# A change to a kernel

A Trainium2 kernel in raw Bass. Each change is traced through the code before it is run; then its result is given, and at the end why.

## The inputs

From the reference program:

~~~python
kernel_name = 'mk_perceiver_d1_seqx_r4_3e5853'
~~~

The reference program's inputs, by name, type and shape:

~~~text
x: float32 [16, 64, 256]
ctx_1024: float32 [16, 256, 256]
mask_BxS2_bk0: bool [16, 256]
L0_xattn_Wq: float32 [256, 256]
L0_xattn_Wkv: float32 [256, 512]
L0_xattn_Wproj: float32 [256, 256]
L0_xattn_bproj: float32 [256]
L0_attn_norm_w: float32 [256]
L0_attn_norm_b: float32 [256]
L0_attn_in_proj_w: float32 [1024, 256]
L0_attn_conv_w: float32 [512, 1, 4]
L0_attn_conv_b: float32 [512]
L0_attn_x_proj_w: float32 [33, 512]
L0_attn_dt_w: float32 [512, 1]
L0_attn_dt_b: float32 [512]
L0_attn_A_log: float32 [512, 16]
L0_attn_D_skip: float32 [512]
L0_attn_out_proj_w: float32 [256, 512]
L0_ffn_w_gate: float32 [1024, 256]
L0_ffn_w_up: float32 [1024, 256]
L0_ffn_w_down: float32 [256, 1024]
~~~

## The kernel

This version passes the check below. Parts that the changes do not touch are left out, as marked.

~~~python
from contextlib import ExitStack
import concourse.bass as bass
from concourse import mybir
ALU = mybir.AluOpType
ACT = mybir.ActivationFunctionType
AX = mybir.AxisListType.X
F32 = mybir.dt.float32
BF16 = mybir.dt.bfloat16
U8 = mybir.dt.uint8
P = 128
B, L, D = 16, 64, 256
LK = 256
H, HD = 16, 16
KD = D // P
NT = B * L // P
TK = 2 * LK
UNITS = 8
DI, DS, DC = 512, 16, 4
NC = DI // P
TG = 512
NG = B * L // TG
SG = TG // L
FI = 1024
NFI = FI // P
EPS = 1e-5
HUGE = 3.4028234663852886e38
QSCALE = HD ** -0.5
MAGIC = 12582912.0
VEC_CONVW, VEC_CONVB, VEC_DTW, VEC_DTB, VEC_D, VEC_ALOG, VEC_NW, VEC_NB = 0, 16, 20, 24, 28, 32, 96, 98
# ... lines 30 to 34 left out
NH, GT = 2, TG // P
HN = DS // NH
HU = 2 * HN * L
NHU = NG * NC * NH * GT
NSLOT = NG * NC * NH
RING_H, RING_X = 4, 5
LAG_ACC = 3
PE, ACTE, DVE, POOL, SP = "tensor", "scalar", "vector", "pool", "sync"
# ... lines 43 to 51 left out
class Tile:
    def __init__(self, i, c):
        self.i, self.c, self.par = i, c, c % 2
        self.t = i * 2 + c
        self.half = i + c // 2
    def step(self, n):
        return Tile(self.i, self.c + n)
def build(nc, x, ctx_t, mask, wq, wkv, wproj, bproj, vecs, cons, win, wall, wout, wg, wu, wd, out):
    with ExitStack() as ctx:
        def sb(name, shape, dt=F32):
            return ctx.enter_context(nc.sbuf_tensor(name, shape, dt))
        from_one = {e: [] for e in (PE, ACTE, DVE, POOL, SP)}
        def sem(name, by=None):
            s = ctx.enter_context(nc.semaphore(name))
            if by is not None:
                from_one[by].append(s)
            return s
# ... lines 69 to 71 left out
        identb = sb("identb", [P, P], BF16)
        eps = sb("eps", [P, 1])
        neg_half = sb("neg_half", [P, 1])
        resid = sb("resid", [P, NT, D])
# ... lines 76 to 103 left out
        wgq = sb("wgq", [P, KD, FI], BF16)
        wuq = sb("wuq", [P, KD, FI], BF16)
        wdq = sb("wdq", [P, NFI, D], BF16)
        wsum = sb("wsum", [P, 3])
        wmean = sb("wmean", [P, 3])
# ... lines 109 to 120 left out
        wkv_sb = first_use(22528, 1024).rearrange("p (k n) -> p k n", k=KD)
        wq_sb = first_use(23552, 512).rearrange("p (k n) -> p k n", k=KD)
        mask_sb = first_use(24064, 1024).bitcast(U8)
        xn1 = first_use(25088, 256)
        xn1t = first_use(25344, 256).rearrange("p (k t) -> p k t", k=KD)
        wproj_sb = first_use(25600, 512).rearrange("p (k n) -> p k n", k=KD)
# ... lines 127 to 130 left out
        h_sb = both[:, 20480:24576].rearrange("p (k n) -> p k n", k=RING_H)
        ut = both[:, 24576:26624].rearrange("p (i s d) -> p i s d", i=2, s=SG)
        f_h = [u_sb[:, k, 0:D] for k in range(2)]
        f_hi = [u_sb[:, k, D:2 * D] for k in range(2)]
# ... lines 135 to 149 stand in the diff
        def bank(k, n=1):
            return ps[:, 512 * k:512 * (k + n)]
        o_ps = bank(4)
        o_view = o_ps.rearrange("p (g r q) -> p g r q", g=4, r=2)
# ... lines 154 to 161 left out
        ln_stats = [sem(f"ln_stats{n}", DVE) for n in range(3)]
        ln_mv = [sem(f"ln_mv{n}", DVE) for n in range(3)]
        ln_ve = [sem(f"ln_ve{n}", POOL) for n in range(3)]
        ln_rstd = [sem(f"ln_rstd{n}", POOL) for n in range(3)]
        ln_out = [sem(f"ln_out{n}", DVE) for n in range(3)]
        xb_ready = sem("xb_ready", POOL)
        x1t_ready, x1t_sb = sem("x1t_ready", PE), sem("x1t_sb", ACTE)
        q_ready, q2_ready = sem("q_ready", PE), sem("q2_ready", DVE)
        k_ready = [sem("k_ready0", PE), sem("k_ready1", PE)]
        k_sb = [sem("k_sb0", ACTE), sem("k_sb1", DVE)]
        v_ready = [sem("v_ready0", PE), sem("v_ready1", PE)]
        v_in_sb = [sem("v_in_sb0", ACTE), sem("v_in_sb1", DVE)]
        maskf_ready = sem("maskf_ready", DVE)
        s_ready = sem("s_ready", PE)
        masked = sem("masked", DVE)
        expd = sem("expd", ACTE)
        rden_ready = sem("rden_ready", DVE)
        normed = sem("normed", POOL)
        pt_ready = sem("pt_ready", PE)
        pt_in_sb = [sem("pt_in_sb0", ACTE), sem("pt_in_sb1", DVE)]
        pv_done = sem("pv_done", PE)
        o_even_ready, att_ready = sem("o_even_ready", DVE), sem("att_ready", DVE)
        proj_ready, y1_ready = sem("proj_ready", PE), sem("y1_ready", DVE)
        resid_ready = sem("resid_ready", POOL)
        x3t_ready, xnt_ready = sem("x3t_ready", PE), sem("xnt_ready", ACTE)
        w_abs, w_sum, w_mean = sem("w_abs", ACTE), sem("w_sum"), sem("w_mean")
        w_inv, w_step = sem("w_inv"), sem("w_step")
        a_exp, a_ready = sem("a_exp"), sem("a_ready")
        inproj_ready, z_sb = sem("inproj_ready", PE), sem("z_sb", ACTE)
        conv_step, xc_ready = sem("conv_step", DVE), sem("xc_ready", ACTE)
        z_silu = sem("z_silu", ACTE)
        pr_ready, bsb_ready = sem("pr_ready", PE), sem("bsb_ready", ACTE)
        bounced, dt_loaded, delta_ready = sem("bounced"), sem("dt_loaded"), sem("delta_ready", ACTE)
        bt_ready, bt_sb, bd_ready = sem("bt_ready", PE), sem("bt_sb", DVE), sem("bd_ready", POOL)
        u_ready, ut_ready = sem("u_ready", POOL), sem("ut_ready", PE)
        ut_dve, ut_act = sem("ut_dve", DVE), sem("ut_act", ACTE)
        c_loaded = [sem(f"c_loaded{n}") for n in range(NH * GT)]
        da_zero, da_ready = sem("da_zero", POOL), sem("da_ready", ACTE)
        db_ready, h_ready = sem("db_ready", PE), sem("h_ready", DVE)
# ... lines 201 to 211 stand in the diff
        N_FIRST, N_LOADED, N_LOADED2 = 16 * 3, 16 * 5, 16 * 3
        N_CONSTS, N_LATE_CONSTS = 4, 4 + 1 + NC
        def count(n):
            return (max(n, 0) if isinstance(n, int) else n) + 1
        def start(eng, name):
            for s in from_one[name]:
                eng.sem_inc(s, 1)
        def lagged(tile, u, lag, first, fn, only=None):
            v = u - lag
            if v >= UNITS or v < 0 and first:
                return
            if only is None or v % UNITS in only:
                fn(tile if v >= 0 else tile.step(-1), v % UNITS)
        def over_tiles(eng, body):
            body(Tile(0, 0), True, False, None)
            for i in range((NT - 4) // 2):
                body(Tile(i, 1), False, False, None)
                body(Tile(i, 2), False, False, None)
            body(Tile(0, NT - 3), False, False, "sum")
            body(Tile(0, NT - 2), False, False, "round")
            body(Tile(0, NT - 1), False, True, None)
        class Half:
            def __init__(self, hu):
                self.hu, self.g, self.idx = hu, hu // (NC * NH * GT), hu // (NH * GT)
                self.c, self.nh, self.tt = self.idx % NC, hu // GT % NH, hu % GT
                self.slot = hu // GT
# ... lines 238 to 310 stand in the diff
            start(sp, SP)
            sp.dma_start(wkv_sb[:], wkv.rearrange("(k p) n -> p k n", p=P)).then_inc(loaded_kv, 16)
            def load_ctx(tile):
                sp.wait_ge(v_ready[1], count(tile.t - 1))
                sp.dma_start(ctx_sb[:, tile.par], ctx_t[bass.ds(tile.t, 1)].rearrange("a p k n -> (a p) k n")
                             ).then_inc(ctx_loaded[tile.par], 16)
            load_ctx(Tile(0, 0))
            sp.dma_start(mask_sb[:], mask).then_inc(loaded_mask, 16)
            sp.dma_start(resid[:, 1:], x[P:].rearrange("(t p) d -> p t d", p=P)).then_inc(loaded, 16)
            sp.dma_start(vec[:], vecs).then_inc(loaded, 16)
            load_ctx(Tile(0, 1))
# ... lines 322 to 324 left out
            for n, w in enumerate((wg, wu, wd)):
# ... lines 326 to 333 left out
            for g in range(NG):
# ... lines 335 to 337 left out
                sp.wait_ge(delta_ready, count(g * NC))
# ... lines 339 to 361 left out
        def _(pe):
            start(pe, PE)
            def scores(tile, u):
# ... lines 365 to 370 left out
                for bb in range(2):
                    for v in (u, u + 1):
                        rows = slice(32 * (v % 4), 32 * (v % 4) + 32)
                        mm = pe.matmul(bank(v % 2)[:, bb * LK:(bb + 1) * LK],
# ... lines 375 to 378 left out
            def turn_probs(tile, u):
                pe.wait_ge(normed, count(tile.t * 16 + (2 * u + 2)))
                pe.wait_ge(pt_in_sb[u % 2], count(tile.t * 4 + u // 2))
                for q in range(2):
                    for kt in range(2):
                        tr = pe.transpose(bank(2 + u % 2)[:, (q * 2 + kt) * P:(q * 2 + kt + 1) * P],
                                          sm[:, u, q * LK + kt * P:q * LK + (kt + 1) * P], ident)
                tr.then_inc(pt_ready, 1)
            def values(tile, u):
# ... lines 388 to 394 left out
                for bb in range(2):
                    for kt in range(2):
                        for j in range(4):
                            mm = pe.matmul(o_ps[32 * j:32 * j + 32, (hf * 2 + bb) * P:(hf * 2 + bb + 1) * P],
# ... lines 399 to 401 left out
            def keys(tile, hf):
# ... lines 403 to 407 left out
                for k in range(KD):
                    mm = pe.matmul(bank(6 - hf), wkv_sb[:, k, hf * P:(hf + 1) * P], ctx_sb[:, tile.par, k],
                                   start=k == 0, stop=k == KD - 1)
                mm.then_inc(k_ready[hf], 1)
            def queries_in(tile):
                pe.wait_ge(ln_out[0], count(tile.t + 1))
                pe.wait_ge(xnt_ready, count(tile.t * 2 - 4))
                for k in range(KD):
                    tr = pe.transpose(bank(7)[:, k * P:(k + 1) * P], xn1[:, k * P:(k + 1) * P], ident)
                tr.then_inc(x1t_ready, 1)
            def queries(tile):
                pe.wait_ge(x1t_sb, count(tile.t + 1))
                pe.wait_ge(k_sb[0], count(tile.t + 1))
                for hf in range(KD):
                    for k in range(KD):
                        mm = pe.matmul(bank(6)[:, hf * P:(hf + 1) * P], wq_sb[:, k, hf * P:(hf + 1) * P],
                                       xn1t[:, k], start=k == 0, stop=k == KD - 1)
                mm.then_inc(q_ready, 1)
            def vals(tile, bb):
# ... lines 427 to 430 left out
                for kt in range(2):
                    for k in range(KD):
                        mm = pe.matmul(bank(5 + bb)[:, kt * D:(kt + 1) * D],
# ... lines 434 to 522 left out
            def x_proj(g, c, k, free):
                pe.wait_ge(free[0], count(free[1]))
                pe.wait_ge(xc_ready, count(g * NC + c + 1))
                mm = pe.matmul(bank(k), wall_sb[:, c], xc[:, ring_x(g, c)], start=c == 0, stop=c == NC - 1)
                if c == NC - 1:
                    mm.then_inc(pr_ready, 1)
            def turn_b(g, k, free):
# ... lines 530 to 532 left out
                for s in range(SG):
                    for r in range(2):
                        out_v = bank(k)[L * r:L * (r + 1), 0:GT * DS].rearrange("p (t h s n) -> p t h s n", t=GT, h=NH, s=2)
                        mm = pe.matmul(out_v[:, s // 2, :, s % 2], bsb[:, s * L:(s + 1) * L], rows[:, :, r],
                                       start=True, stop=True)
                mm.then_inc(bt_ready, 1)
            def turn_u(i, half, k, free):
                pe.wait_ge(free[0], count(free[1]))
                pe.wait_ge(u_ready, count(i + 1))
                for s in range(4):
                    at = (half * 4 + s) * L
                    for r in range(2):
                        mm = pe.matmul(bank(k)[L * r:L * (r + 1), s * P:(s + 1) * P],
                                       u_sb[:, i % 2, at:at + L], ident, start=True, stop=True)
                mm.then_inc(ut_ready, 1)
            def seed(i):
# ... lines 549 to 556 left out
                for tt in range(GT):
                    mm = pe.matmul(bank(4 + i % 2)[:, tt * P:(tt + 1) * P],
# ... lines 559 to 561 left out
            def inflow(hu):
# ... lines 563 to 568 left out
                if e.idx in (2, 3):
                    pe.wait_ge(ut_act, count((e.idx - 2) * 2 + e.tt // 2 + 1))
                else:
                    pe.wait_ge(ut_dve, count((e.idx if e.idx < 2 else e.idx - 2) * 2 + e.tt // 2 + 1))
                pe.wait_ge(bd_ready, count(e.g * NH * GT + e.block + 1))
                for s in range(2):
                    for r in range(2):
                        out_v = bank(2 * (hu % 2) + r).rearrange("p (n s t) -> p n s t", s=2, t=L)
                        mm = pe.matmul(out_v[:, :, s], ut[L * r:L * (r + 1), e.idx % 2, 2 * e.tt + s],
                                       bd[L * r:L * (r + 1), e.nh, e.tt, s * HN // 2 * L:(s + 1) * HN // 2 * L],
                                       start=True, stop=True, skip_group_check=True)
                mm.then_inc(db_ready, 1)
            def accumulate(hu):
                e = Half(hu)
                pe.wait_ge(g_ready, count(hu + 1))
                for n in range(HN):
                    mm = pe.matmul(bank(4 + e.idx % 2)[:, e.tt * P:(e.tt + 1) * P], h_sb[:, hu % RING_H, n * P:(n + 1) * P], ident, start=False,
                                   stop=e.nh == NH - 1 and n == HN - 1, is_transpose=True, skip_group_check=True)
                mm.then_inc(y_acc, 1)
            def turn_gated(g, tt, k, free):
                pe.wait_ge(free[0], count(free[1]))
                pe.wait_ge(yz_ready, count(g * NC + NC))
                for c in range(NC):
                    tr = pe.transpose(bank(k)[:, c * P:(c + 1) * P], zst[:, g, tt, c * P:(c + 1) * P], ident)
                tr.then_inc(yzt_ready, 1)
            def out_proj(g, half, k, free):
                pe.wait_ge(free[0], count(free[1]))
                for tt in (2 * half, 2 * half + 1):
                    pe.wait_ge(yz_sb, count(g * GT + tt + 1))
                    for c in range(NC):
# ... lines 599 to 604 stand in the diff
            project(t7, False)
            turn_b(0, 3, (pt_in_sb[1], NT * 4))
            turn_u(0, 0, 6, (z_sb, NC))
# ... lines 608 to 610 left out
            for hu in range(NHU):
                inflow(hu)
                if hu >= LAG_ACC:
                    accumulate(hu - LAG_ACC)
                if hu == 4:
                    turn_u(1, 0, 6, (ut_dve, 1))
                if hu == 5:
                    turn_u(1, 1, 7, (ut_dve, 2))
                if hu == 7:
                    pe.wait_ge(ut_dve, count(3))
# ... lines 621 to 655 left out
                if hu == 40:
                    turn_u(6, 0, 7, (ut_dve, 7))
                    turn_u(6, 1, 6, (ut_dve, 8))
                if hu == 43:
                    turn_gated(0, 0, 7, (ut_dve, 9))
                    turn_gated(0, 1, 6, (ut_dve, 10))
                if hu == 44:
                    out_proj(0, 0, 7, (yz_sb, 1))
                if hu == 45:
                    turn_gated(0, 2, 6, (yz_sb, 2))
                if hu == 46:
                    turn_gated(0, 3, 7, (x2_ready, 2))
                if hu == 47:
                    out_proj(0, 1, 6, (yz_sb, 3))
                if hu == 49:
                    turn_u(7, 0, 7, (yz_sb, 4))
                if hu == 50:
# ... lines 673 to 681 stand in the diff
            act.dma_start(con[:], cons).then_inc(loaded_first, 16)
            act.dma_start(resid[:, 0], x[0:P]).then_inc(loaded_first, 16)
            act.dma_start(wq_sb[:], wq.rearrange("(k p) n -> p k n", p=P)).then_inc(loaded_first, 16)
            def copy_keys(tile):
                act.wait_ge(k_ready[0], count(tile.t + 1))
                act.wait_ge(s_ready, count(tile.t * 8 - 8))
                act.activation(kt_sb[:, tile.par, 0], bank(6), ACT.Copy).then_inc(k_sb[0], 1)
            def copy_vals(tile):
                act.wait_ge(v_ready[0], count(tile.t + 1))
                act.wait_ge(pv_done, count(tile.t * 2 - 2))
                act.activation(v_sb[:, tile.par, 0].rearrange("p k d -> p (k d)"), bank(5), ACT.Copy
                               ).then_inc(v_in_sb[0], 1)
            def copy_x1t(tile):
                act.wait_ge(x1t_ready, count(tile.t + 1))
                act.wait_ge(q_ready, count(tile.t))
                act.activation(xn1t[:].rearrange("p k t -> p (k t)"), bank(7)[:, 0:D], ACT.Copy).then_inc(x1t_sb, 1)
            def exps(tile, u):
                act.wait_ge(masked, count(tile.t * 16 + (2 * u + 2)))
                act.wait_ge(rden_ready, count(tile.t * 8 + (u - 7)))
                for q in range(2):
                    s = sm[:, u, q * LK:(q + 1) * LK]
                    act.activation(s, s, ACT.Exp, scale=-1.0, bias=negmax[:, u, q:q + 1],
                                   accum_out=den[:, u, q:q + 1]).then_inc(expd, 1)
# ... lines 705 to 709 left out
            def copy_xnt(tile, b=7):
                act.wait_ge(x3t_ready, count(tile.t + 1))
                for k in range(KD):
                    act.activation(xnt[:, k, bass.ds(tile.t * P, P)], bank(b)[:, k * P:(k + 1) * P], ACT.Identity,
                                   scale=vec[:, VEC_NW + k:VEC_NW + k + 1], bias=vec[:, VEC_NB + k:VEC_NB + k + 1]
                                   ).then_inc(xnt_ready, 1)
            def body(tile, first, last, weights):
                nxt, prev = tile.step(1), tile.step(-1)
# ... lines 718 to 757 left out
            def silu_gates(g):
                act.wait_ge(z_sb, count(g * NC + NC))
                gates = zst[:, g].rearrange("p t d -> p (t d)")
# ... lines 761 to 766 left out
            def softplus(g):
                act.wait_ge(dt_loaded, 16 * (g + 1))
                act.wait_ge(u_ready, count(g * NC))
                for c in range(NC):
                    act.activation(delta[:, ring_x(g, c)], dtb[:], ACT.Softplus,
                                   scale=vec[:, VEC_DTW + c:VEC_DTW + c + 1],
                                   bias=vec[:, VEC_DTB + c:VEC_DTB + c + 1]).then_inc(delta_ready, 1)
# ... lines 774 to 793 left out
            def copy_yz(g, tt, k):
                act.wait_ge(yzt_ready, count(g * GT + tt + 1))
                if g == 0 and tt < 2:
                    act.wait_ge(bt_ready, count(NG))
                    act.wait_ge(bounced, 16 * NG)
                    act.wait_ge(proj_ready, count(NT))
                else:
                    act.wait_ge(outproj_ready, count(g * GT + tt - 1))
                act.activation(yz[:, tt % 2], bank(k), ACT.Copy).then_inc(yz_sb, 1)
# ... lines 803 to 847 left out
            copy_yz(0, 0, 7)
            copy_yz(0, 1, 6)
            copy_yz(0, 2, 6)
# ... lines 851 to 879 stand in the diff
            dve.memset(ones[:], 1.0).then_inc(consts, 1)
            dve.memset(eps[:], EPS).then_inc(consts, 1)
            dve.memset(neg_half[:], -0.5).then_inc(consts, 1)
            dve.memset(bank(4), 0.0).then_inc(consts, 1)
            dve.wait_ge(loaded_first, N_FIRST)
            def ln_first(n, tile, src, src_sem, src_val):
                if src_sem is not None:
                    dve.wait_ge(src_sem, count(src_val))
                dve.wait_ge(ln_mv[n], count(tile.t))
                dve.bn_stats(stats[n][:], src).then_inc(ln_stats[n], 1)
# ... lines 890 to 897 left out
            def x_of(tile):
                return resid[:, bass.ds(tile.t, 1)].rearrange("p a d -> p (a d)")
# ... lines 900 to 902 left out
            def copy_keys(tile):
                dve.wait_ge(k_ready[1], count(tile.t + 1))
                dve.wait_ge(s_ready, count(tile.t * 8 - 8))
                dve.tensor_copy(kt_sb[:, tile.par, 1], bank(5)).then_inc(k_sb[1], 1)
# ... lines 907 to 961 left out
            def body(tile, first, last, weights):
                nxt, prev = tile.step(1), tile.step(-1)
# ... lines 964 to 1059 left out
            def scan(hu):
                e = Half(hu)
                if hu == 0:
                    dve.wait_ge(v_ready[1], count(NT))
                    dve.wait_ge(q_ready, count(NT))
                    dve.wait_ge(w_step, 9)
                dve.wait_ge(db_ready, count(hu + 1))
                dve.wait_ge(da_ready, count(HN * (e.slot + 1)))
                dve.wait_ge(y_acc, count(hu - RING_H + 1))
                dve.tensor_tensor_scan(h_sb[:, hu % RING_H], da[e.slot % 2][:, e.tt * HU:(e.tt + 1) * HU],
                                       bank(2 * (hu % 2), 2), 0.0, ALU.mult, ALU.add).then_inc(h_ready, 1)
            def gate(i):
                g, c = i // NC, i % NC
                dve.wait_ge(y_acc, count(NH * GT * (i + 1)))
                dve.wait_ge(z_silu, count(g + 1))
                gates = zst[:, g, :, c * P:(c + 1) * P]
                dve.tensor_tensor(gates, bank(4 + i % 2).rearrange("p (t d) -> p t d", t=GT), gates, ALU.mult
                                  ).then_inc(yz_ready, 1)
# ... lines 1078 to 1082 left out
            def copy_ut(i, half, k):
                dve.wait_ge(ut_ready, count(2 * i + half + 1))
                dve.wait_ge(db_ready, count(NH * GT * (i - 1)))
                dve.tensor_copy(ut[:, i % 2, half * 4:half * 4 + 4].rearrange("p s d -> p (s d)"), bank(k)
                                ).then_inc(ut_dve, 1)
            def add_scan(g, half):
                dve.wait_ge(resid_ready, count(NT))
# ... lines 1090 to 1158 stand in the diff
            dve.wait_ge(v_ready[1], count(NT))
            dve.wait_ge(q_ready, count(NT))
            dve.wait_ge(proj_ready, count(NT))
            copy_b(0, 3)
            copy_ut(0, 0, 6)
            copy_ut(0, 1, 7)
            for hu in range(NHU):
# ... lines 1166 to 1172 left out
                if hu in (9, 10, 13, 14):
                    c = (9, 10, 13, 14).index(hu)
# ... lines 1175 to 1188 left out
                if hu == 44:
                    add_scan(0, 0)
                if hu == 47:
                    add_scan(0, 1)
                if hu == 49:
# ... lines 1194 to 1216 stand in the diff
            def rstds(n, tile):
                pool.wait_ge(ln_mv[n], count(tile.t + 1))
                pool.tensor_tensor(vareps[n][:], meanvar[n][:, 1:2], eps[:], ALU.add).then_inc(ln_ve[n], 1)
                pool.wait_ge(ln_ve[n], count(tile.t + 1))
                pool.wait_ge(ln_out[n], count(tile.t))
                pool.tensor_tensor(rstd[n][:], vareps[n][:], neg_half[:], ALU.pow).then_inc(ln_rstd[n], 1)
            def x_of(tile):
                return resid[:, bass.ds(tile.t, 1)].rearrange("p a d -> p (a d)")
            def add_bias(tile):
                pool.wait_ge(ln_out[0], count(tile.t + 1))
                pool.tensor_tensor(x_of(tile), x_of(tile), bproj_sb[:], ALU.add).then_inc(xb_ready, 1)
            def normalise(tile, u):
                pool.wait_ge(rden_ready, count(tile.t * 8 + (u + 1)))
                pool.sem_inc(passed, 1)
                for q in range(2):
                    s = sm[:, u, q * LK:(q + 1) * LK]
                    pool.tensor_scalar(s, s, rden[:, u, q:q + 1], 1.0, ALU.mult, ALU.mult).then_inc(normed, 1)
            def body(tile, first, last, weights):
                nxt, prev = tile.step(1), tile.step(-1)
# ... lines 1236 to 1246 left out
            def pool_resid(tile):
                pool.wait_ge(ln_out[1], count(tile.t + 1))
                pool.tensor_tensor(x_of(tile), y1[:], z[:], ALU.add).then_inc(resid_ready, 1)
# ... lines 1250 to 1257 left out
            def spread_b(g, nh, tt):
                pool.wait_ge(bt_sb, count(g + 1))
                if g:
                    pool.wait_ge(db_ready, count((NC - 1) * NH * GT + nh * GT + tt + 1))
                pool.tensor_tensor(
                    bd[:, nh, tt].rearrange("p (n t) -> p n t", n=HN),
                    con[:, CON_M64:CON_M64 + L].unsqueeze(1).broadcast_to([P, HN, L]),
                    bt[:, tt, nh].unsqueeze(2).broadcast_to([P, HN, L]),
                    ALU.mult).then_inc(bd_ready, 1)
            def weigh(hu):
                e = Half(hu)
                pool.wait_ge(h_ready, count(hu + 1))
                pool.wait_ge(c_loaded[e.block], 16 * (e.g + 1))
                h = h_sb[:, hu % RING_H]
                pool.tensor_tensor(h, h, cb[:, e.nh, e.tt], ALU.mult).then_inc(g_ready, 1)
            def u_of(g, c):
                pool.wait_ge(delta_ready, count(g * NC + c + 1))
                pool.wait_ge(xc_ready, count(g * NC + c + 1))
# ... lines 1276 to 1287 stand in the diff
            for k in range(2):
                pool.memset(da[k].rearrange("p (s t) -> p s t", t=L)[:, :, 0:1], 0.0).then_inc(da_zero, 1)
            spread_b(0, 0, 0)
            rstds(1, t7)
            u_of(0, 0)
            spread_b(0, 0, 1)
            for hu in range(NHU):
# ... lines 1295 to 1299 left out
                    pool_resid(t7)
                if hu in (2, 5, 7):
                    u_of(0, (2, 5, 7).index(hu) + 1)
                if hu in (23, 24, 36, 39):
# ... lines 1304 to 1316 stand in the diff
    from concourse.bass_utils import run_bass_kernel_spmd
    a = {k: np.asarray(v) for k, v in inputs.items()}
    def per_partition(v):
        v = v.reshape(v.shape[0] // P, P, *v.shape[1:])
# ... lines 1321 to 1362 left out
~~~

## The check

Each version is built for the chip and then run in the instruction-level simulator with its race detector on. The run must end, and the outputs must be finite and agree with the reference within bounds. A version can fail by a data race, a semaphore race, a deadlock, NaN or inf, wrong values, a read of memory that it has not written, or a refusal by the build. The simulator fills memory that was never written with NaN and refuses most reads of bytes that still belong to an earlier tile.

## Change 1, to the kernel above

~~~diff
--- before.py
+++ after.py
@@ -135,15 +135,16 @@
         f_hqb = [dtb[:, P * k:P * (k + 1)].bitcast(BF16) for k in range(2)]
         f_hqtb = [dtb[:, P * (2 + k):P * (3 + k)].bitcast(BF16).rearrange("p (k t) -> p k t", k=KD)
                   for k in range(2)]
-        f_s = [sb(f"f_s{k}", [P, 16]) for k in range(2)]
+        f_s = [sb(f"f_s{t}", [P, 16]) for t in range(NT)]
         f_sg = [xc[:, 2 * k:2 * k + 2].rearrange("p a t -> p (a t)") for k in range(2)]
         f_gu = [zst[:, 0, 2 * k:2 * k + 2].rearrange("p a t -> p (a t)") for k in range(2)]
         f_gi = [delta[:, 2 * k:2 * k + 2].rearrange("p a t -> p (a t)") for k in range(2)]
         f_gqb = [bd[:, 0, k].bitcast(BF16) for k in range(2)]
         f_gqtb = [bd[:, 1, k].bitcast(BF16).rearrange("p (k t) -> p k t", k=NFI) for k in range(2)]
         f_o = [y1, z]
-        (C_ST, C_MV, C_VE, C_RS, C_M, C_CL, C_INV, C_SG, C_SU, C_M2) = (0, 6, 8, 9, 10, 11, 12, 13, 14, 15)
-        f_s2 = [sb(f"f_s2{k}", [P, 4]) for k in range(2)]
+        (C_ST, C_MV, C_VE, C_RS, C_M, C_CL, C_INV, C_SG, C_SU) = (0, 6, 8, 9, 10, 11, 12, 13, 14)
+        f_s2 = [sb(f"f_s2{t}", [P, 5]) for t in range(NT)]
+        C_M2, C_CL2, C_INV2, C_A, C_OUT = range(5)
         wq3 = [w[:].rearrange("p k n -> p (k n)") for w in (wgq, wuq, wdq)]
         wscratch = delta[:, 0:4].rearrange("p c t -> p (c t)")
         ps = ctx.enter_context(nc.psum_tensor("ps", [P, 8 * 512], F32))
@@ -201,11 +202,14 @@
         g_ready, y_seed, y_acc = sem("g_ready", POOL), sem("y_seed", PE), sem("y_acc", PE)
         yz_ready, yzt_ready, yz_sb = sem("yz_ready", DVE), sem("yzt_ready", PE), sem("yz_sb", ACTE)
         outproj_ready, x2_ready = sem("outproj_ready", PE), sem("x2_ready", DVE)
-        f_st, f_gu_ready = sem("f_st", DVE), sem("f_gu_ready", DVE)
-        f_dve, f_pool, f_hq = sem("f_dve", DVE), sem("f_pool", POOL), sem("f_hq", DVE)
+        f_st, f_ve, f_rs = sem("f_st", DVE), sem("f_ve", POOL), sem("f_rs", POOL)
+        f_xn, f_max, f_cl = sem("f_xn", POOL), sem("f_max", DVE), sem("f_cl", DVE)
+        f_inv, f_sgs = sem("f_inv", DVE), sem("f_sgs", DVE)
+        f_hi_ready, f_hq = sem("f_hi_ready", POOL), sem("f_hq", POOL)
         f_hqt, f_hqt_sb = sem("f_hqt", PE), sem("f_hqt_sb", ACTE)
         f_gate, f_up, f_silu = sem("f_gate", PE), sem("f_up", PE), sem("f_silu", ACTE)
-        f_dve2 = sem("f_dve2", DVE)
+        f_gu_ready, f_cl2, f_inv2 = sem("f_gu_ready", DVE), sem("f_cl2", DVE), sem("f_inv2", DVE)
+        f_a, f_os, f_gi_ready = sem("f_a", DVE), sem("f_os", DVE), sem("f_gi_ready", ACTE)
         f_gq, f_gqt, f_gqt_sb = sem("f_gq", DVE), sem("f_gqt", PE), sem("f_gqt_sb", ACTE)
         f_down, f_out = sem("f_down", PE), sem("f_out", DVE)
         stored = [sem("stored0", SP), sem("stored1", SP)]
@@ -238,73 +242,8 @@
                 self.block = self.nh * GT + self.tt
         def ring_x(g, c):
             return (g * NC + c) % RING_X
-        def over_ffn(eng, step, then=None):
-            step(Tile(0, 0), False, True, True)
-            if then is not None:
-                then()
-            for i in range((NT - 4) // 2):
-                step(Tile(i, 1), True, True, True)
-                step(Tile(i, 2), True, True, True)
-            step(Tile(0, NT - 3), True, True, True)
-            step(Tile(0, NT - 2), True, True, False)
-            step(Tile(0, NT - 1), True, False, False)
-        N_FD1, N_FD2 = 6, 5
-        def ffn_pe(pe, turn_gated, out_proj):
-            tb = bank(6).bitcast(BF16)
-            tb2 = bank(7).bitcast(BF16)
-            def inputs(tile, first=False):
-                k = tile.par
-                if first:
-                    pe.wait_ge(x2_ready, count(NT // NG))
-                pe.wait_ge(f_hq, count(tile.t + 1))
-                pe.wait_ge(f_hqt_sb, count(tile.t))
-                for j in range(KD):
-                    tr = pe.transpose(tb[:, j * P:(j + 1) * P], f_hqb[k][:, j * P:(j + 1) * P], identb[:])
-                tr.then_inc(f_hqt, 1)
-                pe.wait_ge(f_hqt_sb, count(tile.t + 1))
-                pe.wait_ge(f_silu, count(tile.t))
-                if first:
-                    pe.wait_ge(yz_ready, count(NG * NC))
-                for n in range(2):
-                    for j in range(KD):
-                        mm = pe.matmul(bank(4 + n), f_hqtb[k][:, j], wgq[:, j, n * 512:(n + 1) * 512],
-                                       start=j == 0, stop=j == KD - 1)
-                mm.then_inc(f_gate, 1)
-                pe.wait_ge(f_gu_ready, count(tile.t))
-                if first:
-                    pe.wait_ge(h_ready, count(NHU))
-                for n in range(2):
-                    for j in range(KD):
-                        mm = pe.matmul(bank(n), f_hqtb[k][:, j], wuq[:, j, n * 512:(n + 1) * 512],
-                                       start=j == 0, stop=j == KD - 1)
-                mm.then_inc(f_up, 1)
-            def activations(tile):
-                k = tile.par
-                pe.wait_ge(f_gq, count(tile.t + 1))
-                pe.wait_ge(f_gqt_sb, count(tile.t))
-                for j in range(NFI):
-                    tr = pe.transpose(tb2[:, j * P:(j + 1) * P], f_gqb[k][:, j * P:(j + 1) * P], identb[:])
-                tr.then_inc(f_gqt, 1)
-                pe.wait_ge(f_gqt_sb, count(tile.t + 1))
-                pe.wait_ge(f_out, count(tile.t - 1))
-                for j in range(NFI):
-                    mm = pe.matmul(bank(2 + k)[:, 0:D], f_gqtb[k][:, j], wdq[:, j], start=j == 0, stop=j == NFI - 1)
-                mm.then_inc(f_down, 1)
-            def step(tile, before, nxt, after):
-                if nxt:
-                    inputs(tile.step(1))
-                activations(tile)
-            pe.wait_ge(w_step, 9)
-            inputs(Tile(0, 0), True)
-            g = NG - 1
-            turn_gated(g, 0, 6, (f_hqt_sb, 1))
-            turn_gated(g, 1, 7, (yz_sb, g * GT))
-            out_proj(g, 0, 6, (yz_sb, g * GT + 1))
-            turn_gated(g, 2, 7, (yz_sb, g * GT + 2))
-            turn_gated(g, 3, 6, (x2_ready, g * GT + 2))
-            out_proj(g, 1, 7, (yz_sb, g * GT + 3))
-            pe.wait_ge(x2_ready, count(NT))
-            over_ffn(pe, step)
+        f_turn = [bank(4)[:, P * k:P * (k + 1)].bitcast(BF16) for k in range(2)]
+        f_down_ps = bank(4)[:, D:2 * D]
         block = ctx.enter_context(nc.Block())
         @block.sync
         def _(sp):
@@ -599,6 +538,49 @@
                         mm = pe.matmul(bank(k)[:, tt % 2 * D:(tt % 2 + 1) * D], yz[:, tt % 2, c * P:(c + 1) * P],
                                        wout_sb[:, c], start=c == 0, stop=c == NC - 1)
                     mm.then_inc(outproj_ready, 1)
+            def turn_input(t):
+                pe.wait_ge(f_hq, count(t + 1))
+                if t == 0:
+                    pe.wait_ge(yz_ready, count(NG * NC - 1))
+                pe.wait_ge(f_hqt_sb, count(t - 1))
+                for j in range(KD):
+                    tr = pe.transpose(f_turn[t % 2][:, j * P:(j + 1) * P], f_hqb[t % 2][:, j * P:(j + 1) * P], identb[:])
+                tr.then_inc(f_hqt, 1)
+            def gates(t):
+                if t == 0:
+                    pe.wait_ge(ut_dve, count(2 * (NG * NC - 2)))
+                pe.wait_ge(f_hqt_sb, count(t + 1))
+                pe.wait_ge(f_silu, count(t))
+                for n in range(2):
+                    for j in range(KD):
+                        mm = pe.matmul(bank(6 + n), f_hqtb[t % 2][:, j], wgq[:, j, n * 512:(n + 1) * 512],
+                                       start=j == 0, stop=j == KD - 1)
+                mm.then_inc(f_gate, 1)
+            def up(t):
+                if t == 0:
+                    pe.wait_ge(h_ready, count(NHU - 1))
+                pe.wait_ge(f_gu_ready, count(t))
+                for n in range(2):
+                    for j in range(KD):
+                        mm = pe.matmul(bank(n), f_hqtb[t % 2][:, j], wuq[:, j, n * 512:(n + 1) * 512],
+                                       start=j == 0, stop=j == KD - 1)
+                mm.then_inc(f_up, 1)
+            def activations(t):
+                if t == 0:
+                    pe.wait_ge(yz_ready, count(NG * NC))
+                pe.wait_ge(f_gq, count(t + 1))
+                pe.wait_ge(f_gqt_sb, count(t))
+                for j in range(NFI):
+                    tr = pe.transpose(bank(5).bitcast(BF16)[:, j * P:(j + 1) * P], f_gqb[t % 2][:, j * P:(j + 1) * P],
+                                      identb[:])
+                tr.then_inc(f_gqt, 1)
+            def down(t):
+                pe.wait_ge(f_gqt_sb, count(t + 1))
+                pe.wait_ge(f_out, count(t))
+                for j in range(NFI):
+                    mm = pe.matmul(f_down_ps, f_gqtb[t % 2][:, j], wdq[:, j], start=j == 0, stop=j == NFI - 1)
+                mm.then_inc(f_down, 1)
+            pe.wait_ge(w_step, 9)
             for c in range(NC):
                 x_proj(0, c, 5, (z_sb, NC - 1))
             pe.wait_ge(xnt_ready, count(NT * 2 - 2))
@@ -673,9 +655,41 @@
                     turn_u(7, 1, 6, (x2_ready, 4))
                 if hu % (NH * GT) == 5 and NH * GT <= hu < NHU - NH * GT:
                     seed(hu // (NH * GT) + 1)
-            for hu in range(NHU - LAG_ACC, NHU):
-                accumulate(hu)
-            ffn_pe(pe, turn_gated, out_proj)
+                if hu == NHU - 3:
+                    turn_input(0)
+                if hu == NHU - 2:
+                    gates(0)
+            accumulate(NHU - 3)
+            up(0)
+            turn_input(1)
+            accumulate(NHU - 2)
+            gates(1)
+            accumulate(NHU - 1)
+            up(1)
+            turn_gated(1, 0, 2, (h_ready, NHU))
+            activations(0)
+            turn_gated(1, 1, 2, (yz_sb, GT + 1))
+            turn_input(2)
+            out_proj(1, 0, 3, (h_ready, NHU))
+            down(0)
+            gates(2)
+            up(2)
+            turn_gated(1, 2, 2, (yz_sb, GT + 2))
+            activations(1)
+            turn_gated(1, 3, 2, (yz_sb, GT + 3))
+            turn_input(3)
+            out_proj(1, 1, 3, (x2_ready, GT + 2))
+            down(1)
+            gates(3)
+            for t in range(2, NT):
+                if t + 1 < NT:
+                    up(t + 1)
+                activations(t)
+                if t + 2 < NT:
+                    turn_input(t + 2)
+                down(t)
+                if t + 2 < NT:
+                    gates(t + 2)
         @block.scalar
         def _(act):
             start(act, ACTE)
@@ -851,29 +865,43 @@
             copy_yz(0, 3, 7)
             for sl in range(12, NSLOT):
                 slot(sl)
-            def inputs(tile):
-                k = tile.par
-                act.wait_ge(f_hqt, count(tile.t + 1))
-                act.wait_ge(f_up, count(tile.t - 1))
-                act.activation(f_hqtb[k].rearrange("p k t -> p (k t)"), bank(6).bitcast(BF16)[:, 0:D], ACT.Copy
+            def copy_input(t):
+                act.wait_ge(f_hqt, count(t + 1))
+                act.wait_ge(f_up, count(t - 1))
+                act.activation(f_hqtb[t % 2].rearrange("p k t -> p (k t)"), f_turn[t % 2], ACT.Copy
                                ).then_inc(f_hqt_sb, 1)
-                act.wait_ge(f_gate, count(tile.t + 1))
-                act.wait_ge(f_gu_ready, count(tile.t - 1))
-                act.activation(f_sg[k], bank(4, 2), ACT.Silu, scale=f_s[k][:, C_SG:C_SG + 1]).then_inc(f_silu, 1)
-            def step(tile, before, nxt, after):
-                if nxt:
-                    inputs(tile.step(1))
-                act.wait_ge(f_gqt, count(tile.t + 1))
-                act.wait_ge(f_down, count(tile.t - 1))
-                act.activation(f_gqtb[tile.par].rearrange("p k t -> p (k t)"), bank(7).bitcast(BF16)[:, 0:FI],
-                               ACT.Copy).then_inc(f_gqt_sb, 1)
+            def silu_gate(t):
+                act.wait_ge(f_gate, count(t + 1))
+                act.wait_ge(f_sgs, count(t + 1))
+                act.wait_ge(f_gu_ready, count(t - 1))
+                act.activation(f_sg[t % 2], bank(6, 2), ACT.Silu, scale=f_s[t][:, C_SG:C_SG + 1]).then_inc(f_silu, 1)
+            def round_inner(t):
+                act.wait_ge(f_a, count(t + 1))
+                act.wait_ge(f_gq, count(t - 1))
+                act.activation(f_gi[t % 2], f_gu[t % 2], ACT.Copy, scale=f_s2[t][:, C_A:C_A + 1], bias=MAGIC
+                               ).then_inc(f_gi_ready, 1)
+            def copy_inner(t):
+                act.wait_ge(f_gqt, count(t + 1))
+                act.wait_ge(f_down, count(t - 1))
+                act.activation(f_gqtb[t % 2].rearrange("p k t -> p (k t)"), bank(5).bitcast(BF16)[:, 0:FI], ACT.Copy
+                               ).then_inc(f_gqt_sb, 1)
             act.wait_ge(y_seed, count(NG * NC))
             act.wait_ge(u_ready, count(NG * NC))
+            copy_input(0)
+            silu_gate(0)
+            copy_input(1)
+            silu_gate(1)
             act.wait_ge(db_ready, count(NHU))
-            inputs(Tile(0, 0))
-            for tt, k in enumerate((6, 7, 7, 6)):
-                copy_yz(1, tt, k)
-            over_ffn(act, step)
+            for t in range(NT):
+                round_inner(t)
+                if t < 2:
+                    copy_yz(1, 2 * t, 2)
+                copy_inner(t)
+                if t < 2:
+                    copy_yz(1, 2 * t + 1, 2)
+                if t + 2 < NT:
+                    copy_input(t + 2)
+                    silu_gate(t + 2)
         @block.vector
         def _(dve):
             start(dve, DVE)
@@ -1090,69 +1118,57 @@
                 for tt in (2 * half, 2 * half + 1):
                     r = resid[:, g * GT + tt]
                     dve.wait_ge(outproj_ready, count(g * GT + 2 * half + 2))
-                    dve.tensor_tensor(r, bank((6 if half else 7) if g == 0 else (7 if half else 6))
+                    dve.tensor_tensor(r, bank((6 if half else 7) if g == 0 else 3)
                                       [:, tt % 2 * D:(tt % 2 + 1) * D], r, ALU.add).then_inc(x2_ready, 1)
-            def ffn_statistics(tile):
-                s = f_s[tile.par]
-                dve.wait_ge(f_dve, count(tile.t * N_FD1 - N_FD1))
-                dve.bn_stats(s[:, C_ST:C_ST + 6], x_of(tile)).then_inc(f_st, 1)
-                dve.wait_ge(f_st, count(tile.t * 2 + 1))
+            def input_row(t):
+                return resid[:, t]
+            def ffn_statistics(t):
+                s = f_s[t]
+                dve.wait_ge(x2_ready, count(t + 1))
+                dve.bn_stats(s[:, C_ST:C_ST + 6], input_row(t)).then_inc(f_st, 1)
+                dve.wait_ge(f_st, count(t * 2 + 1))
                 dve.sem_inc(passed, 1)
                 dve.bn_aggr(s[:, C_MV:C_MV + 2], s[:, C_ST:C_ST + 6]).then_inc(f_st, 1)
-            def inputs(tile):
-                k, s = tile.par, f_s[tile.par]
+            def input_scale(t):
+                s = f_s[t]
                 def col(c, n=1):
                     return s[:, c:c + n]
-                def done(j):
-                    return tile.t * N_FD1 + j
-                dve.wait_ge(f_pool, count(tile.t * 2 + 2))
-                dve.tensor_scalar(f_h[k], x_of(tile), col(C_MV), col(C_RS), ALU.subtract, ALU.mult).then_inc(f_dve, 1)
-                dve.wait_ge(f_dve, count(done(1)))
-                dve.tensor_reduce(col(C_M), f_h[k], AX, ALU.max, apply_absolute_value=True).then_inc(f_dve, 1)
-                dve.wait_ge(f_dve, count(done(2)))
-                dve.tensor_scalar(col(C_CL), col(C_M), EPS, 1.0 / 127.0, ALU.max, ALU.mult).then_inc(f_dve, 1)
-                dve.wait_ge(f_dve, count(done(3)))
-                dve.reciprocal(col(C_INV), col(C_CL)).then_inc(f_dve, 1)
-                dve.wait_ge(f_silu, count(tile.t - 1))
-                dve.tensor_scalar(col(C_SG, 2), wmean[:, 0:2], col(C_CL), None, ALU.mult).then_inc(f_dve, 1)
-                dve.wait_ge(f_dve, count(done(5)))
-                dve.tensor_scalar(f_hi[k], f_h[k], col(C_INV), MAGIC, ALU.mult, ALU.add).then_inc(f_dve, 1)
-                dve.wait_ge(f_dve, count(done(6)))
-                dve.wait_ge(f_hqt, count(tile.t - 1))
-                dve.tensor_scalar(f_hqb[k], f_hi[k], MAGIC, 127.0, ALU.subtract, ALU.min).then_inc(f_hq, 1)
-            def output(tile):
-                k = tile.par
-                dve.wait_ge(f_down, count(tile.t + 1))
-                dve.wait_ge(stored[k], count(tile.half * 16))
-                dve.scalar_tensor_tensor(f_o[k][:], bank(2 + k)[:, 0:D], f_s2[k][:, 3:4], x_of(tile), ALU.mult, ALU.add
-                                         ).then_inc(f_out, 1)
-            def step(tile, before, nxt, after):
-                k, s, s2 = tile.par, f_s[tile.par], f_s2[tile.par]
-                def done(j):
-                    return tile.t * N_FD2 + j
-                if nxt:
-                    inputs(tile.step(1))
-                dve.wait_ge(f_silu, count(tile.t + 1))
-                dve.wait_ge(f_up, count(tile.t + 1))
-                dve.scalar_tensor_tensor(f_gu[k], bank(0, 2), s[:, C_SU:C_SU + 1], f_sg[k], ALU.mult, ALU.mult
-                                         ).then_inc(f_gu_ready, 1)
-                if before:
-                    output(tile.step(-1))
-                dve.wait_ge(f_gu_ready, count(tile.t + 1))
-                dve.tensor_reduce(s2[:, 0:1], f_gu[k], AX, ALU.max, apply_absolute_value=True).then_inc(f_dve2, 1)
-                if after:
-                    ffn_statistics(tile.step(2))
-                dve.wait_ge(f_dve2, count(done(1)))
-                dve.tensor_scalar(s2[:, 1:2], s2[:, 0:1], EPS, 1.0 / 127.0, ALU.max, ALU.mult).then_inc(f_dve2, 1)
-                dve.wait_ge(f_dve2, count(done(2)))
-                dve.reciprocal(s2[:, 2:3], s2[:, 1:2]).then_inc(f_dve2, 1)
-                dve.wait_ge(f_out, count(tile.t - 1))
-                dve.tensor_tensor(s2[:, 3:4], s2[:, 1:2], wmean[:, 2:3], ALU.mult).then_inc(f_dve2, 1)
-                dve.wait_ge(f_dve2, count(done(4)))
-                dve.tensor_scalar(f_gi[k], f_gu[k], s2[:, 2:3], MAGIC, ALU.mult, ALU.add).then_inc(f_dve2, 1)
-                dve.wait_ge(f_dve2, count(done(5)))
-                dve.wait_ge(f_gqt, count(tile.t - 1))
-                dve.tensor_scalar(f_gqb[k], f_gi[k], MAGIC, 127.0, ALU.subtract, ALU.min).then_inc(f_gq, 1)
+                dve.wait_ge(f_xn, count(t + 1))
+                dve.tensor_reduce(col(C_M), f_h[t % 2], AX, ALU.max, apply_absolute_value=True).then_inc(f_max, 1)
+                dve.wait_ge(f_max, count(t + 1))
+                dve.tensor_scalar(col(C_CL), col(C_M), EPS, 1.0 / 127.0, ALU.max, ALU.mult).then_inc(f_cl, 1)
+                dve.wait_ge(f_cl, count(t + 1))
+                dve.reciprocal(col(C_INV), col(C_CL)).then_inc(f_inv, 1)
+                dve.tensor_scalar(col(C_SG, 2), wmean[:, 0:2], col(C_CL), None, ALU.mult).then_inc(f_sgs, 1)
+            def product(t):
+                dve.wait_ge(f_silu, count(t + 1))
+                dve.wait_ge(f_up, count(t + 1))
+                dve.wait_ge(f_gi_ready, count(t - 1))
+                dve.tensor_tensor_reduce(f_gu[t % 2], bank(0, 2), f_sg[t % 2], 1.0, 0.0, ALU.mult, ALU.abs_max,
+                                         f_s2[t][:, C_M2:C_M2 + 1]).then_inc(f_gu_ready, 1)
+            def inner_scale(t):
+                s2, up_scale = f_s2[t], f_s[t][:, C_SU:C_SU + 1]
+                def col(c):
+                    return s2[:, c:c + 1]
+                dve.wait_ge(f_gu_ready, count(t + 1))
+                dve.wait_ge(f_sgs, count(t + 1))
+                dve.tensor_scalar(col(C_CL2), col(C_M2), up_scale, EPS, ALU.mult, ALU.max).then_inc(f_cl2, 1)
+                dve.wait_ge(f_cl2, count(t + 1))
+                dve.reciprocal(col(C_INV2), col(C_CL2)).then_inc(f_inv2, 1)
+                dve.wait_ge(f_inv2, count(t + 1))
+                dve.tensor_scalar(col(C_A), col(C_INV2), up_scale, 127.0, ALU.mult, ALU.mult).then_inc(f_a, 1)
+                dve.tensor_scalar(col(C_OUT), col(C_CL2), wmean[:, 2:3], 1.0 / 127.0, ALU.mult, ALU.mult
+                                  ).then_inc(f_os, 1)
+            def inner_to_bf16(t):
+                dve.wait_ge(f_gi_ready, count(t + 1))
+                dve.wait_ge(f_gqt, count(t - 1))
+                dve.tensor_scalar(f_gqb[t % 2], f_gi[t % 2], MAGIC, 127.0, ALU.subtract, ALU.min).then_inc(f_gq, 1)
+            def output(t):
+                dve.wait_ge(f_down, count(t + 1))
+                dve.wait_ge(f_os, count(t + 1))
+                dve.wait_ge(stored[t % 2], count(t // 2 * 16))
+                dve.scalar_tensor_tensor(f_o[t % 2][:], f_down_ps, f_s2[t][:, C_OUT:C_OUT + 1], input_row(t),
+                                         ALU.mult, ALU.add).then_inc(f_out, 1)
             pick_heads(t7)
             add_proj(t7)
             dve.wait_ge(pv_done, count(NT * 2))
@@ -1194,23 +1210,27 @@
                     copy_ut(7, 0, 7)
                 if hu == 50:
                     copy_ut(7, 1, 6)
-                if hu == 51:
-                    dve.wait_ge(x2_ready, count(NT // NG))
-                    ffn_statistics(Tile(0, 0))
-                    ffn_statistics(Tile(0, 1))
-            def finish_scan():
-                add_scan(NG - 1, 0)
-                add_scan(NG - 1, 1)
-                dve.wait_ge(x2_ready, count(NT))
-            dve.wait_ge(ut_ready, count(2 * NG * NC))
-            inputs(Tile(0, 0))
-            gate(NG * NC - 1)
+                if hu in (51, 55, 60):
+                    ffn_statistics((51, 55, 60).index(hu))
+                if hu in (54, 58):
+                    input_scale((54, 58).index(hu))
             dve.wait_ge(yzt_ready, count(GT))
-            dve.wait_ge(yz_ready, count(NG * NC))
-            dve.wait_ge(db_ready, count(NHU))
-            dve.wait_ge(da_ready, count(HN * NSLOT))
-            over_ffn(dve, step, finish_scan)
-            output(Tile(0, NT - 1))
+            for t in range(NT):
+                product(t)
+                inner_scale(t)
+                if t + 2 < NT:
+                    input_scale(t + 2)
+                if t == 0:
+                    gate(NG * NC - 1)
+                    dve.wait_ge(db_ready, count(NHU))
+                else:
+                    output(t - 1)
+                inner_to_bf16(t)
+                if t in (1, 3):
+                    add_scan(NG - 1, t // 2)
+                if t + 3 < NT:
+                    ffn_statistics(t + 3)
+            output(NT - 1)
         @block.gpsimd
         def _(pool):
             start(pool, POOL)
@@ -1276,12 +1296,28 @@
                 pool.wait_ge(ut_ready, count(2 * (g * NC + c - 1)))
                 pool.tensor_tensor(u_sb[:, c % 2], delta[:, ring_x(g, c)], xc[:, ring_x(g, c)], ALU.mult
                                    ).then_inc(u_ready, 1)
-            def ffn_rstd(tile):
-                s = f_s[tile.par]
-                pool.wait_ge(f_st, count(tile.t * 2 + 2))
-                pool.tensor_tensor(s[:, C_VE:C_VE + 1], s[:, C_MV + 1:C_MV + 2], eps[:], ALU.add).then_inc(f_pool, 1)
-                pool.wait_ge(f_pool, count(tile.t * 2 + 1))
-                pool.tensor_tensor(s[:, C_RS:C_RS + 1], s[:, C_VE:C_VE + 1], neg_half[:], ALU.pow).then_inc(f_pool, 1)
+            def normal_input(t):
+                s = f_s[t]
+                pool.wait_ge(f_st, count(t * 2 + 2))
+                pool.tensor_tensor(s[:, C_VE:C_VE + 1], s[:, C_MV + 1:C_MV + 2], eps[:], ALU.add).then_inc(f_ve, 1)
+                pool.wait_ge(f_ve, count(t + 1))
+                pool.tensor_tensor(s[:, C_RS:C_RS + 1], s[:, C_VE:C_VE + 1], neg_half[:], ALU.pow).then_inc(f_rs, 1)
+                if t == 0:
+                    pool.wait_ge(ut_ready, count(2 * NG * NC))
+                pool.wait_ge(f_rs, count(t + 1))
+                pool.wait_ge(f_hi_ready, count(t - 1))
+                pool.tensor_scalar(f_h[t % 2], resid[:, t], s[:, C_MV:C_MV + 1], s[:, C_RS:C_RS + 1], ALU.subtract,
+                                   ALU.mult).then_inc(f_xn, 1)
+            def round_input(t):
+                pool.wait_ge(f_inv, count(t + 1))
+                pool.wait_ge(f_hq, count(t - 1))
+                pool.tensor_scalar(f_hi[t % 2], f_h[t % 2], f_s[t][:, C_INV:C_INV + 1], MAGIC, ALU.mult, ALU.add
+                                   ).then_inc(f_hi_ready, 1)
+                if t == 0:
+                    pool.wait_ge(delta_ready, count(NG * NC))
+                pool.wait_ge(f_hi_ready, count(t + 1))
+                pool.wait_ge(f_hqt, count(t - 1))
+                pool.tensor_scalar(f_hqb[t % 2], f_hi[t % 2], MAGIC, 127.0, ALU.subtract, ALU.min).then_inc(f_hq, 1)
             pool.wait_ge(s_ready, count(NT * 8))
             pool.wait_ge(pt_ready, count(NT * 8))
             pool.wait_ge(w_step, 9)
@@ -1304,13 +1340,13 @@
                     u_of(1, (23, 24, 36, 39).index(hu))
                 if 27 <= hu < 27 + NH * GT:
                     spread_b(1, (hu - 27) // GT, (hu - 27) % GT)
-                if hu == 52:
-                    ffn_rstd(Tile(0, 0))
-                    ffn_rstd(Tile(0, 1))
-            def step(tile, before, nxt, after):
-                if after:
-                    ffn_rstd(tile.step(2))
-            over_ffn(pool, step)
+                if hu in (52, 56):
+                    normal_input((52, 56).index(hu))
+                if hu in (55, 59):
+                    round_input((55, 59).index(hu))
+            for t in range(2, NT):
+                normal_input(t)
+                round_input(t)
 def kernel(**inputs):
     import numpy as np
     import concourse.bacc as bacc
~~~

### Trace

1. Hunks in order.
- Tiles: `f_s` and `f_s2` go from two copies to one per tile, with `f_s2` five wide.
- Semaphores: `f_dve`, `f_pool` and `f_dve2` are replaced by one semaphore per step.
- `over_ffn` and `ffn_pe` go. `f_turn` becomes two 128-word slots of bank 4 (words 0–255), and `f_down_ps` becomes words 256–511 of bank 4.
- PE: `turn_input` (bank 4), `gates` (6, 7), `up` (0, 1), `activations` (5), `down` (4), interleaved with the scan tail. `turn_gated(1, …)` moves to bank 2 and `out_proj(1, …)` to bank 3.
- ACT: `copy_input`, `silu_gate`, `round_inner`, `copy_inner`.
- DVE: `tensor_tensor_reduce`, new scales, `output`, and a new loop.
- Pool: `normal_input` and `round_input`.

2. Space and shapes. `f_s` grows by 6·64 = 384 bytes per partition. `f_s2` goes from 2·16 to 8·20 bytes. The growth is about half a KiB. `C_SG, 2` uses columns 13 and 14 of 16, and `range(5)` fits width 5. A turn slot is 128 words = 256 bf16 = D. The bank 5 transposes hold 8·128 bf16 = 2 KiB, exactly one bank.

3. Arithmetic. Does the unscaled product change the result? With M = max|up·silu|, CL2 = max(M·su, EPS), A = 127·su/CL2, and output scale CL2·wmean/127. The old code had the same quantities with su inside `f_gu`. `wmean` is a mean of absolute weights, so su is not negative, and the result matches up to rounding. `round_inner` has a per-partition scale and an immediate bias, and ACTIVATE takes both. `tensor_tensor_reduce` reads one PSUM and one SBUF tensor, which stays within one PSUM tensor input per VectorE instruction.

4. Entry, PE hu=61. `turn_input(0)` needs `f_hq` at 2, from Pool hu=55. That needs `f_inv` from DVE hu=54, which needs `f_xn` from Pool hu=52, which needs statistics from DVE hu=51. The order is acyclic. Bank 4 belonged to gate(6), and `yz_ready, count(7)` covers it. `accumulate` then works on idx 7, bank 5.

5. `gates(0)` at hu=62 waits for `ut_dve, count(12)`. DVE copies idx 0, 1 and 4–7, two halves each, so 12 is the total and banks 6 and 7 are free. `up(0)` needs `h_ready, count(63)`: scan(62), the last reader of banks 0 and 1, is done.

6. Could the tail deadlock? `up(1)` needs product(0), which needs `f_silu` 1 and `f_up` 1, both earlier on their queues. gate(7) needs accumulate(63), issued before `up(1)`. `activations(0)` needs `f_gq` from `inner_to_bf16(0)`, which waits for `round_inner(0)`, behind silu_gate(1), whose `gates(1)` has been issued. `out_proj(1, 0)` needs the first two `copy_yz`, and the second follows `copy_inner(0)`. `turn_input(2)` needs Pool's round_input(2), fed by DVE `input_scale(2)` before gate(7). `out_proj(1, 1)` needs `x2_ready` 6 from `add_scan` at t=1. At t=4, statistics(7) needs x2_ready 8 from `add_scan` at t=3. No cycle appears.

7. Reused SBUF.
- `f_sg` over `xc`: ACT waits `u_ready, count(8)`.
- `f_gu` over `zst` half 0: `yzt_ready, count(GT)`.
- `f_gqb` and `f_gqtb` over `bd`: DVE and ACT each wait `db_ready, count(NHU)`.
- `f_h` over `u_sb`: `ut_ready, count(16)`.
- `f_hqb` over `dtb`: `delta_ready, count(8)`.
- `f_gi` over `delta`: the `u_ready` wait for Pool's reads, and the `f_a` wait, raised behind the scans' `da_ready` waits, for ACT's own `decay` reads.
Second rounds: `f_gi_ready, count(t - 1)` protects `f_gu`, `f_gq, count(t - 1)` protects `f_gi`, and `f_hi_ready, count(t - 1)` protects `f_h`. The DVE reduction of `f_h` is behind `f_inv`, which Pool waited for. Each set is closed.

8. Bank 4, DVE against PE: can output(t-1) read while `turn_input(t+2)` writes? PE passes `activations(t)` first, which waits `f_gq, count(t + 1)`. DVE issues `output(t - 1)` before `inner_to_bf16(t)`, and its queue is strict FIFO. This pair is ordered.

9. Bank 4, ACT against PE: can `copy_input(t+2)` read words 0–255 while `down(t)` writes words 256–511? For t=2, PE runs `turn_input(4)`, then `down(2)`, whose waits are `f_gqt_sb, count(3)` and `f_out, count(2)`. The first comes from copy_inner(2). On ACT the next instruction after copy_inner(2) is `copy_input(4)`, waiting `f_hqt, count(5)` and `f_up, count(3)`. turn_input(4) and up(2) precede down(2) on PE, so those can already hold. One completion of copy_inner(2) can release both. `down(2)` has no wait on `f_hqt_sb` 5 (that is in gates(4), after it), and `copy_input(4)` has no wait on `f_down` 3.

10. Are the bytes disjoint enough? The words differ, so no value is overwritten. The Trainium skill's PSUM page says that a TensorE write and a ScalarE read in the same bank and quadrant collide even at disjoint columns, and should be guarded by bank and quadrant. Both accesses cover all 128 partitions. The removed code kept these apart: input turns in bank 6, down in bank `2 + k`.

11. Same pair elsewhere. At t=0, `out_proj(1, 0)` sits between turn_input(2) and down(0); its wait on copy_yz(1, 1) precedes copy_input(2) on ACT, so it does not order the pair either. Also, DVE `output(t)` and ACT `copy_input(t+2)` both read bank 4 without an edge. Banks 2 and 3 are clean: `yz_sb` and `x2_ready` pace them.

12. Weighing. Counts, values and progress hold in the printed lines. The one fault found is bank 4 shared by `f_turn` and `f_down_ps`, with `copy_input(t+2)` and `down(t)` unordered from t=0 on. The forecast is a PSUM bank conflict, with doubt left because the bytes are disjoint and a byte-level detector would let it pass.

Verdict before the run: it fails with a data race (chance of passing: 45 in 100).

### Result

The version was refused by the build.

~~~text
AssertionError: tensor_tensor_reduce: (op0=mult, op1=abs_max) has no custom-DVE op; supported combos are [('add', 'add'), ('add', 'max'), ('add', 'min'), ('mult', 'add'), ('mult', 'max'), ('subtract', 'max')]
  line 1396, in kernel: build(nc, *args)
  line 905, in build: @block.vector
  line 1219, in _: product(t)
  line 1147, in product: dve.tensor_tensor_reduce(f_gu[t % 2], bank(0, 2), f_sg[t % 2], 1.0, 0.0, ALU.mult, ALU.abs_max,
~~~

## Trying a fix

The message says that `tensor_tensor_reduce` has no op for (mult, abs_max); its list offers mult only with add or max. `product` asks for that pair to write `f_gu` and its largest magnitude in one instruction; step 3 checked operands, not the pair. (mult, max) would build but lose negative peaks. A repair can supply the plain product, then an absolute maximum of finished data: `tensor_tensor`, then the `tensor_reduce` form that `input_scale` uses, with its own semaphore before `C_CL2` reads `C_M2`. No other printed line uses the refused call. Separately, step 9's bank 4 pair is real: `down(t)` can write while `copy_input(t+2)` reads. PE has already issued `turn_input(t+2)`, so a wait on `f_hqt_sb` in `down` orders them without moving a bank.

~~~diff
--- before.py
+++ after.py
@@ -210,4 +210,5 @@
         f_gate, f_up, f_silu = sem("f_gate", PE), sem("f_up", PE), sem("f_silu", ACTE)
         f_gu_ready, f_cl2, f_inv2 = sem("f_gu_ready", DVE), sem("f_cl2", DVE), sem("f_inv2", DVE)
+        f_max2 = sem("f_max2", DVE)
         f_a, f_os, f_gi_ready = sem("f_a", DVE), sem("f_os", DVE), sem("f_gi_ready", ACTE)
         f_gq, f_gqt, f_gqt_sb = sem("f_gq", DVE), sem("f_gqt", PE), sem("f_gqt_sb", ACTE)
@@ -578,4 +579,6 @@
                 pe.wait_ge(f_gqt_sb, count(t + 1))
                 pe.wait_ge(f_out, count(t))
+                if t + 2 < NT:
+                    pe.wait_ge(f_hqt_sb, count(t + 3))
                 for j in range(NFI):
                     mm = pe.matmul(f_down_ps, f_gqtb[t % 2][:, j], wdq[:, j], start=j == 0, stop=j == NFI - 1)
@@ -1145,6 +1148,5 @@
                 dve.wait_ge(f_up, count(t + 1))
                 dve.wait_ge(f_gi_ready, count(t - 1))
-                dve.tensor_tensor_reduce(f_gu[t % 2], bank(0, 2), f_sg[t % 2], 1.0, 0.0, ALU.mult, ALU.abs_max,
-                                         f_s2[t][:, C_M2:C_M2 + 1]).then_inc(f_gu_ready, 1)
+                dve.tensor_tensor(f_gu[t % 2], bank(0, 2), f_sg[t % 2], ALU.mult).then_inc(f_gu_ready, 1)
             def inner_scale(t):
                 s2, up_scale = f_s2[t], f_s[t][:, C_SU:C_SU + 1]
@@ -1152,4 +1154,6 @@
                     return s2[:, c:c + 1]
                 dve.wait_ge(f_gu_ready, count(t + 1))
+                dve.tensor_reduce(col(C_M2), f_gu[t % 2], AX, ALU.max, apply_absolute_value=True).then_inc(f_max2, 1)
+                dve.wait_ge(f_max2, count(t + 1))
                 dve.wait_ge(f_sgs, count(t + 1))
                 dve.tensor_scalar(col(C_CL2), col(C_M2), up_scale, EPS, ALU.mult, ALU.max).then_inc(f_cl2, 1)
~~~

The refused call is gone, and both replacements use forms already present in the kernel. `f_max2` rises once per tile and finishes before `f_a` lets ACT read on. The new wait in `down` needs `copy_input(t+2)`, whose turn, `up(t)` and `copy_yz` inputs are issued before `down(t)`, so no cycle is seen. One more semaphore is needed. The remaining risk is a later build refusal, such as the scaled Copy in `round_inner`, or a hidden race. Chance of passing: 72 in 100.

The patched version passed the check.

The run confirms that the patched version builds and passes the check; it was not run on a chip. Splitting the call cures the refusal and gives up the fused reduction for one more instruction per tile. The wait in `down` gives up overlap between `down(t)` and `copy_input(t+2)`; no run tested it alone, so the check's need of it is unproven. Moving `f_down_ps` to another bank, with its own waits, is another place to mend.

## Why change 1 failed

The builder has `tensor_tensor_reduce` only for the pairs of operations that the message lists, and (mult, abs_max) is not among them. The lookup is made while the vector block is traced, at the first `product(t)`, so operands, seeds and ordering play no part. The rule comes from the message. Before the change, `scalar_tensor_tensor` formed the product and a separate `tensor_reduce` took the absolute maximum, so no such pair was needed.

On a chip. The build refuses this version, so no program exists and nothing reaches a chip.

The trace in hindsight. Step 3 went wrong. It took up `tensor_tensor_reduce` and closed it with "which stays within one PSUM tensor input per VectorE instruction". That settled the operands' memories; the pair of operations was assumed to exist. As far as the printed lines show, both the fused instruction and its reduction were new and needed checking against the builder's list. The printed code marks the place; the list itself shows only in the message.

The counts recounted in steps 2, 4 and 5 hold. Steps 9 to 11 named a second fault, and the printed waits do leave `copy_input(t+2)` and `down(t)` unordered in bank 4. No run shows that conflict: the build stopped first, and the patched version already carries the wait in `down` that orders the pair. Step 12 forecast a data race from that fault alone, so the verdict named the wrong kind of failure.

To carry over. When a change fuses an elementwise step and a reduction into one instruction, with a pair of operations that the kernel has not used there before, check that the builder supports that exact pair, besides checking operand memories and arithmetic.
